# A change to a kernel

A Trainium2 kernel in raw Bass. Each change is traced through the code before it is run; then its result is given, and at the end why.

## The inputs

From the reference program:

~~~python
kernel_name = 'mk_perceiver_d1_seqx_r8_eab2a7'
~~~

The reference program's inputs, by name, type and shape:

~~~text
x: float32 [1, 128, 512]
ctx_4096: float32 [1, 2048, 512]
L0_attn_w_qkv: float32 [6144, 512]
L0_attn_w_dense: float32 [512, 4096]
L0_ffn_W_gate: float16 [1792, 512]
L0_ffn_W_up: float16 [1792, 512]
L0_ffn_W_down: float16 [512, 1792]
~~~

## The kernel

This version passes the check below. Parts that the changes do not touch are left out, as marked.

~~~python
from contextlib import ExitStack
import concourse.bass as bass
from concourse import mybir
ALU = mybir.AluOpType
ACT = mybir.ActivationFunctionType
AX_X = mybir.AxisListType.X
F32 = mybir.dt.float32
F32R = mybir.dt.float32r
F16 = mybir.dt.float16
BF16 = mybir.dt.bfloat16
U32 = mybir.dt.uint32
P = 128
TB = 4
RAW_SLOTS = 6
EARLY_SLOTS = 3
AHEAD = 4
WT_SLOTS = 12
TP_BANKS = 3
TURN_SLOTS = 4
TURN_LEAD, HIGH_LEAD, LOW_LEAD = 6, 4, 4
LOW_SHARE = 3
DRAIN = 12
ATT_SLOTS = 4
LAST_P, LAST_V = 3, 1
LEAD = 3
EPS = 1e-5
MASKED = -1e30
def plan_blocks(n_ctx, n_kv, n_q):
    blocks = [("ctx", i) for i in range(n_ctx)]
    others = [(kind, i) for i in range(n_kv) for kind in "kv"]
    assert len(others) == AHEAD
    for g in range(AHEAD):
        blocks += [others[g], ("q", g)]
    for g in range(AHEAD, n_q):
        blocks += [("dense", g - AHEAD), ("q", g)]
    return blocks + [("dense", g) for g in range(n_q - AHEAD, n_q)]
def perceiver_layer_kernel(nc: bass.Bass, x, ctx_in, w_qkv, w_dense, w_gate, w_up, w_down, out):
    _, S, D = x.shape
    SK = ctx_in.shape[1]
    HD = w_dense.shape[1]
    M = w_gate.shape[0]
    DH = 128
    KVD = (w_qkv.shape[0] - HD) // 2
    KVH = KVD // DH
    G = HD // KVD
    BW = TB * P
    assert S == P and D == BW and G == TB and SK % BW == 0 and M % (4 * 64) == 0
    SCALE = float(DH) ** -0.5
    NCTX, NKV, NQ = SK // BW, KVD // BW, HD // BW
    BLOCKS = plan_blocks(NCTX, NKV, NQ)
    NB = len(BLOCKS)
    EARLY_BLOCKS = RAW_SLOTS + EARLY_SLOTS
    NU = NB * TB
# ... lines 54 to 60 left out
    PC_IN = D // 4 // 64
    PC_DN = M // 4 // 64
    JG, JD = M // 32, D // 32
    NF = -(-PC_DN // 2)
    with ExitStack() as ctx:
        def sb(name, shape, dt=F32):
            return ctx.enter_context(nc.sbuf_tensor(name, shape, dt))
        def sem(name):
            return ctx.enter_context(nc.semaphore(name))
        raw = sb("raw", [P, RAW_SLOTS, TB, BW])
        wt_hi = sb("wt_hi", [P, WT_SLOTS, BW], F32R)
# ... lines 72 to 74 left out
        x_sb = sb("x_sb", [P, D])
        x1_sb = sb("x1_sb", [P, D])
        xn_sb = sb("xn_sb", [P, D])
        xT_hi = sb("xT_hi", [P, TB, P], F32R)
        xT_lo = sb("xT_lo", [P, TB, P], F32R)
        kT = sb("kT", [P, KVH, P])
        v_hi = sb("v_hi", [P, KVH, P], F32R)
        v_lo = sb("v_lo", [P, KVH, P], F32R)
        qk_sb = sb("qk_sb", [P, BW])
# ... lines 84 to 86 left out
        pT_lo = sb("pT_lo", [P, G * P], F32R)
        aT_hi = sb("aT_hi", [P, ATT_SLOTS, G, P], F32R)
        aT_lo = sb("aT_lo", [P, ATT_SLOTS, G, P], F32R)
        ident = sb("ident", [P, P])
        ident_b = sb("ident_b", [P, P], BF16)
        mask = sb("mask", [P, G, P], BF16)
        stats = sb("stats", [P, 3, 6])
        mv = sb("mv", [P, 3, 2])
        rstd = sb("rstd", [P, 3])
        var_eps = sb("var_eps", [P, 3])
        minus_half = sb("minus_half", [P, 1])
        x_max = sb("x_max", [P, NCTX])
        x_negmax = sb("x_negmax", [P, 2])
        x_sum = sb("x_sum", [P, NCTX])
        x_tot = sb("x_tot", [P, 2])
# ... lines 102 to 107 left out
        xpT_sb = flat[:, SK:2 * SK].rearrange("p (b n) -> p b n", b=NCTX)
        early = flat[:, 2 * SK:2 * SK + EARLY_SLOTS * TB * BW].rearrange("p (s t n) -> p s t n", s=EARLY_SLOTS, t=TB)
        def raw_slot(b):
            if b < EARLY_BLOCKS:
                return b, (raw[:, b] if b < RAW_SLOTS else early[:, b - RAW_SLOTS]), None
            s = (b - EARLY_BLOCKS) % RAW_SLOTS
            return s, raw[:, s], (b - EARLY_BLOCKS if b < EARLY_BLOCKS + RAW_SLOTS else b - RAW_SLOTS)
        def raw_count(b):
            before = raw_slot(b)[2]
            parts = 4 if by_dve[TB * b] else 0 if b == 0 else 1
            return 16 * parts + (0 if before is None else raw_count(before))
        GROW = M * 2
# ... lines 120 to 122 left out
        x2_sb, out_sb = area[:, 0:D], area[:, D:2 * D]
        x3T_hi, x3T_lo = (area[:, n * D:n * D + D // 2].bitcast(F16).rearrange("p (c t) -> p c t", c=TB)
                          for n in (2, 3))
        silu_sb = [area[:, (4 + f) * D:(5 + f) * D] for f in range(NF)]
        h_sb = [area[:, (8 + f) * D:(9 + f) * D] for f in range(NF)]
        assert 12 * D <= down_at and 2 * PC_DN + 2 * NF <= 2 * WT_SLOTS and 2 * NF <= WT_SLOTS
        down_w = [wt_hi[:, k] if k < WT_SLOTS else wt_lo[:, 2 * NF + k - WT_SLOTS] for k in range(2 * PC_DN)]
        hT_hi, hT_lo = wt_lo[:, 0:NF], wt_lo[:, NF:2 * NF]
        bank = [ctx.enter_context(nc.psum_tensor(f"bank{i}", [P, BW], F32)) for i in range(8)]
        tp = bank[0:TP_BANKS]
        x_scores = bank[3:3 + NCTX]
        x_out = bank[7]
        scores, xpose, att_out, dense = bank[4:8]
        def proj_bank(n):
            return dense if n % 2 == 0 and n < 2 * NKV + AHEAD else bank[3]
        raw_landed = [sem(f"raw_landed{i}") for i in range(EARLY_BLOCKS)]
        ctx0_landed = [sem(f"ctx0_landed{c}") for c in range(TB)]
        x_landed = sem("x_landed")
# ... lines 141 to 145 left out
        hi_ready = sem("hi_ready")
        turned_hi_ready = sem("turned_hi_ready")
        shared_lo_ready = sem("shared_lo_ready")
        lo_ready = sem("lo_ready")
        turned_lo_ready = sem("turned_lo_ready")
        unit_used = sem("unit_used")
        var_ready = sem("var_ready")
        rstd_ready = sem("rstd_ready")
        norm_ready = sem("norm_ready")
        xpose_ready = sem("xpose_ready")
        normT_hi_ready = sem("normT_hi_ready")
        normT_lo_ready = sem("normT_lo_ready")
        qkT_ready = sem("qkT_ready")
# ... lines 159 to 162 left out
        x_pv_done = sem("x_pv_done")
        qk_copied = sem("qk_copied")
        v_hi_ready = sem("v_hi_ready")
        v_lo_ready = sem("v_lo_ready")
# ... lines 167 to 177 left out
        dve_done = sem("dve_done")
# ... lines 179 to 188 left out
        result_ready = sem("result_ready")
        def block_src(kind, i):
            if kind == "dense":
                return w_dense[:, i * BW:(i + 1) * BW].rearrange("(t p) n -> p t n", p=P)
            return ctx_in[0][i * BW:(i + 1) * BW].rearrange("(t p) n -> p t n", p=P)
        def wait_lo(eng, u):
            signal = shared_lo_ready if shared[u] else turned_lo_ready if by_dve[u] else lo_ready
            eng.wait_ge(signal, nth_low[u] + 1)
        def quadrant_src(kind, i, q):
            rows = {"q": w_qkv[0:HD], "k": w_qkv[HD:HD + KVD], "v": w_qkv[HD + KVD:]}[kind]
            return rows[i * BW:(i + 1) * BW, q * P:(q + 1) * P].rearrange("(j b) d -> b j d", b=32)
        def wait_block_used(eng, b):
            if by_dve[TB * b]:
                eng.wait_ge(unit_turned, nth[TB * b + TB - 1] + 1)
            else:
                eng.wait_ge(unit_transposed, nth[TB * b + TB - 1] + 1)
# ... lines 205 to 209 left out
        ffn_ops = [j // s for j, s in zip(ffn_j, ffn_step_j)]
        def ffn_view(w, part):
            return ffn_wt[:, w, :].bitcast(F16).rearrange("p (c n h) -> p c n h", c=ffn_pc[w], h=2)[part]
        PROJ = [k for k in BLOCKS if k[0] in "kvq"]
        QK = [k for k in PROJ if k[0] != "v"]
        COPY, XPOSE, SCORE, INVERSE, PROBS, VALUES = range(6)
# ... lines 216 to 227 left out
                due_by = last_unit["dense", k[1]] - TB + 1
                when[k, PROBS] = min(when[k, SCORE] + 7, due_by - LAST_P)
                when[k, VALUES] = min(when[k, PROBS] + 3, due_by - LAST_V)
        X_AHEAD = NCTX * TB + TURN_SLOTS
        PV_AHEAD = NCTX * TB + WT_SLOTS
        STEPS = range(NCTX * TB, NU)
        def ahead(step, lead):
            return max(step + lead + 1, PV_AHEAD + lead - HIGH_LEAD + (step - STEPS[0]) * DRAIN // 16)
        N_LN = 2
        def due(step, stage):
            return [k for k in PROJ if when.get((k, stage)) == step]
        ffn_at = {TB * (NB - 9) + n: (0, n) for n in range(ffn_ops[0])}
        ffn_at |= {TB * (NB - 6) + n: (1, n) for n in range(ffn_ops[1])}
        ffn_at |= {TB * NB - ffn_ops[2] + n: (2, n) for n in range(ffn_ops[2])}
        FFN_AT = EARLY_BLOCKS + RAW_SLOTS
# ... lines 243 to 248 left out
        def _(sp):
            sp.dma_start(x_sb[:], x[0]).then_inc(x_landed, 16)
            def load_ffn(w, i):
                pc = ffn_pc[w]
                dst = ffn_raw[w].bitcast(F16).rearrange("p (j d) -> p j d", j=ffn_j[w])
                src = ffn_dram[w][:, i * pc * 64:(i + 1) * pc * 64].rearrange("(j b) d -> b j d", b=32)
                sp.dma_start(dst[32 * i:32 * i + 32], src).then_inc(ffn_landed[w], 16)
            for b, (kind, i) in enumerate(BLOCKS):
                slot, dst, old = raw_slot(b)
                if old is not None and BLOCKS[old][0] == "ctx":
                    sp.wait_ge(x_pv_done, old + 1)
                elif old is not None:
                    wait_block_used(sp, old)
                if 0 <= b - FFN_AT < 8:
                    load_ffn(*divmod(b - FFN_AT, 4))
                if b == NB - 1:
                    for past in (NB - 6, NB - 5):
                        wait_block_used(sp, past)
                    for q in range(4):
                        load_ffn(2, q)
                if by_dve[TB * b]:
                    for q in (0, 2, 1, 3):
                        part = dst[32 * q:32 * q + 32].rearrange("p t n -> p (t n)").rearrange("p (j d) -> p j d", d=P)
                        sp.dma_start(part, quadrant_src(kind, i, q)).then_inc(raw_landed[slot], 16)
                    continue
                src = block_src(kind, i)
                if b == 0:
                    for c in range(TB):
                        s = slice(c * P, (c + 1) * P)
                        sp.dma_start(dst[:, :, s], src[:, :, s]).then_inc(ctx0_landed[c], 16)
                else:
                    sp.dma_start(dst, src).then_inc(raw_landed[slot], 16)
            sp.wait_ge(result_ready, 1)
            sp.dma_start(out[0], out_sb).then_inc(out_stored, 16)
            sp.wait_ge(out_stored, 16)
        CONSTS = 7
        @block.gpsimd
        def _(pool):
            def inverse_root(k):
                pool.wait_ge(var_ready, k + 1)
                nc.gpsimd.tensor_tensor(rstd[:, k:k + 1], var_eps[:, k:k + 1], minus_half[:],
                                        ALU.pow).then_inc(rstd_ready, 1)
            nc.gpsimd.memset(minus_half[:], -0.5).then_inc(consts_ready, 1)
            nc.gpsimd.memset(ident[:], 0.0).then_inc(consts_ready, 1)
# ... lines 293 to 301 left out
            def lows_to(n):
                for u in range(done[0], min(n, NU)):
                    if by_dve[u] and not shared[u]:
                        pool.wait_ge(turned_hi_ready, nth[u] + 1)
                        nc.gpsimd.tensor_tensor(wt_lo[:, u % WT_SLOTS, :], turned[:, nth[u] % TURN_SLOTS, :],
                                                wt_hi[:, u % WT_SLOTS, :].bitcast(F32),
                                                ALU.subtract).then_inc(turned_lo_ready, 1)
                done[0] = max(done[0], min(n, NU))
# ... lines 310 to 322 left out
        def _(pe):
            done = [0]
            def transposes_to(n):
                for u in range(done[0], min(n, NU)):
                    if by_dve[u]:
                        continue
                    b, c = divmod(u, TB)
                    slot, src, _ = raw_slot(b)
                    tp_bank = tp[nth[u] % TP_BANKS]
                    if b == 0:
                        pe.wait_ge(ctx0_landed[c], 16)
                    elif c == 0:
                        pe.wait_ge(raw_landed[slot], raw_count(b))
                    if nth[u] >= TP_BANKS:
                        wait_lo(pe, tp_units[nth[u] - TP_BANKS])
                    for t in range(TB):
                        last = nc.tensor.transpose(tp_bank[:, t * P:(t + 1) * P],
                                                   src[:, t, c * P:(c + 1) * P], ident[:])
                    last.then_inc(unit_transposed, 1)
                done[0] = max(done[0], min(n, NU))
            def transpose4(dst, tile_of, signal):
                for t in range(TB):
                    last = nc.tensor.transpose(dst[:, t * P:(t + 1) * P], tile_of(t), ident[:])
                last.then_inc(signal, 1)
            def left(n):
                kind, i = PROJ[n]
                if kind == "v":
                    pe.wait_ge(v_lo_ready, i + 1)
                else:
                    pe.wait_ge(qk_copied, QK.index(PROJ[n]) + 1)
            def product(u):
                b, c = divmod(u, TB)
# ... lines 355 to 360 left out
                        pe.wait_ge(aT_lo_ready, i + 1)
                    if first:
                        left(2 * NKV + AHEAD - 2)
                elif kind == "ctx":
                    hi, lo, dst = xT_hi[:, c, :], xT_lo[:, c, :], x_scores[i]
                    if u == 0:
                        pe.wait_ge(normT_lo_ready, 1)
                else:
                    n = PROJ.index((kind, i))
                    hi, lo, dst = xT_hi[:, c, :], xT_lo[:, c, :], proj_bank(n)
                    if c == 0 and n == 0:
                        pe.wait_ge(normT_lo_ready, 2)
                    elif c == 0 and n >= 2:
                        left(n - 1 if proj_bank(n) is proj_bank(n - 1) else n - 2)
                wait_lo(pe, u)
                w_hi, w_lo = wt_hi[:, u % WT_SLOTS, :], wt_lo[:, u % WT_SLOTS, :]
                nc.tensor.matmul(dst[:], hi, w_hi, start=first, stop=False)
                nc.tensor.matmul(dst[:], hi, w_lo, start=False, stop=False)
                nc.tensor.matmul(dst[:], lo, w_hi, start=False, stop=final).then_inc(unit_used, 1)
            pe.wait_ge(consts_ready, CONSTS)
            transposes_to(1)
            pe.wait_ge(norm_ready, 1)
            transpose4(bank[7], lambda t: xn_sb[:, t * P:(t + 1) * P], xpose_ready)
            for u in range(NCTX * TB):
                transposes_to(u + LEAD + 1)
                product(u)
            for b in range(NCTX):
                pe.wait_ge(x_exp_ready, b + 1)
                transpose4(x_scores[b], lambda t: xp_sb[:, b, t * P:(t + 1) * P], x_pT_ready)
            for b in range(NCTX):
                pe.wait_ge(x_pT_copied, b + 1)
                for t in range(TB):
                    mm = nc.tensor.matmul(x_out[:], xpT_sb[:, b, t * P:(t + 1) * P], raw[:, b, t, :],
                                          start=(b == 0 and t == 0), stop=(b == NCTX - 1 and t == TB - 1))
                mm.then_inc(x_pv_done, 1)
            pe.wait_ge(norm_ready, 2)
            transpose4(xpose, lambda t: xn_sb[:, t * P:(t + 1) * P], xpose_ready)
            transposed = {"qk": 0, "probs": 0}
            def xpose_left():
                if transposed["qk"] > 0:
                    pe.wait_ge(qkT_ready, transposed["qk"])
                if transposed["probs"] > 0:
                    pe.wait_ge(pT_lo_ready, transposed["probs"])
            def transpose_qk(j):
                pe.wait_ge(qk_copied, j + 1)
                xpose_left()
                transposed["qk"] += 1
                transpose4(xpose, lambda t: qk_sb[:, t * P:(t + 1) * P], xpose_ready)
            def score(g):
                pe.wait_ge(qkT_ready, QK.index(("q", g)) + 1)
                if g >= 1:
                    pe.wait_ge(exp_ready, G * g)
                nc.tensor.matmul(scores[:], ident_b[:], mask[:].rearrange("p g t -> p (g t)"),
                                 start=True, stop=False)
                for h in range(G):
                    s = slice(h * P, (h + 1) * P)
                    mm = nc.tensor.matmul(scores[:, s], qT[:, s], kT[:, g, :], start=False, stop=(h == G - 1))
                mm.then_inc(scored, 1)
            def transpose_probs(g):
                pe.wait_ge(probs_ready, g + 1)
                xpose_left()
                transposed["probs"] += 1
                transpose4(xpose, lambda t: p_sb[:, t, :], pT_ready)
            def values(g):
                pe.wait_ge(pT_lo_ready, g + 1)
                if g % TB == 0:
                    pe.wait_ge(v_lo_ready, g // TB + 1)
                if g >= 1:
                    pe.wait_ge(aT_lo_ready, g)
                nc.tensor.matmul(att_out[:], v_hi[:, g, :], pT_hi[:], start=True, stop=False)
                nc.tensor.matmul(att_out[:], v_hi[:, g, :], pT_lo[:], start=False, stop=False)
                nc.tensor.matmul(att_out[:], v_lo[:, g, :], pT_hi[:], start=False, stop=True).then_inc(att_ready, 1)
            for step in STEPS:
                transposes_to(step + LEAD + 1)
# ... lines 435 to 446 left out
                product(step)
            pe.wait_ge(norm_ready, 3)
            xpose_left()
            transpose4(xpose, lambda t: xn_sb[:, t * P:(t + 1) * P], xpose_ready)
            def gate_up(f):
                n = 64 * groups[f]
                if f == 0:
                    pe.wait_ge(normT_lo_ready, 3)
                    for w in range(2):
                        pe.wait_ge(ffn_wt_ready[w], ffn_ops[w])
                if f == NF - 1:
                    pe.wait_ge(h_ready, 1)
                for w, dst, signal in ((0, gate_bank[f], gate_ready), (1, up_bank[f], up_ready)):
                    view = ffn_wt[:, w, :].bitcast(F16).rearrange("p (c i m h) -> p c i m h", c=PC_IN, i=4, h=2)
                    for c in range(TB):
                        mv_w = view[:, c // 2, :, 128 * f:128 * f + n, c % 2]
                        o = dst[:, 0:4 * n].rearrange("p (i m) -> p i m", i=4)
                        nc.tensor.matmul(o, x3T_hi[:, c, :], mv_w, start=(c == 0), stop=False)
                        mm = nc.tensor.matmul(o, x3T_lo[:, c, :], mv_w, start=False, stop=(c == TB - 1))
                    mm.then_inc(signal, 1)
            def transpose_h(f):
                pe.wait_ge(h_ready, f + 1)
                if f >= 2:
                    pe.wait_ge(hT_lo_ready, f - 1)
                for t in range(2 * groups[f]):
                    last = nc.tensor.transpose(hT_bank[f][:, t * P:(t + 1) * P], h_sb[f][:, t * P:(t + 1) * P], ident[:])
                last.then_inc(hT_ready, 1)
            def down(f):
                pe.wait_ge(hT_lo_ready, f + 1)
                for t in range(2 * groups[f]):
                    k = 4 * f + t
                    pe.wait_ge(down_w_ready, k + 1)
                    nc.tensor.matmul(x_out[:], hT_hi[:, f, t * P:(t + 1) * P], down_w[k], start=(k == 0), stop=False)
                    mm = nc.tensor.matmul(x_out[:], hT_lo[:, f, t * P:(t + 1) * P], down_w[k], start=False,
                                          stop=(k == 2 * PC_DN - 1))
                if f == NF - 1:
                    mm.then_inc(down_done, 1)
            for f in range(NF + 2):
                if f < NF:
                    gate_up(f)
# ... lines 487 to 491 left out
        def _(act):
            done = [0]
            def high(u, src, signal):
                if u >= WT_SLOTS:
                    act.wait_ge(unit_used, u - WT_SLOTS + 1)
                nc.scalar.activation(wt_hi[:, u % WT_SLOTS, :], src, ACT.Copy).then_inc(signal, 1)
            def highs_to(n):
                for u in range(done[0], min(n, NU)):
                    if not by_dve[u]:
                        act.wait_ge(unit_transposed, nth[u] + 1)
                        high(u, tp[nth[u] % TP_BANKS][:], hi_ready)
                done[0] = max(done[0], min(n, NU))
            turns_done = [0]
            def turned_highs_to(n):
                for u in range(turns_done[0], min(n, NU)):
                    if by_dve[u]:
                        act.wait_ge(unit_turned, nth[u] + 1)
                        high(u, turned[:, nth[u] % TURN_SLOTS, :], turned_hi_ready)
                turns_done[0] = max(turns_done[0], min(n, NU))
            highs_to(1)
            act.wait_ge(xpose_ready, 1)
            nc.scalar.activation(xT_hi[:].rearrange("p c t -> p (c t)"), bank[7][:], ACT.Copy).then_inc(normT_hi_ready, 1)
            for u in range(NCTX * TB):
                highs_to(u + LEAD + 1)
            act.wait_ge(x_negmax_ready, 1)
            for b in range(NCTX):
                nc.scalar.activation(xp_sb[:, b, :], x_scores[b][:], ACT.Exp, bias=x_negmax[:, 0:1],
                                     accum_out=x_sum[:, b:b + 1]).then_inc(x_exp_ready, 1)
            turned_highs_to(PV_AHEAD)
            act.wait_ge(xpose_ready, 2)
            nc.scalar.activation(xT_hi[:].rearrange("p c t -> p (c t)"), xpose[:], ACT.Copy).then_inc(normT_hi_ready, 1)
            for step in STEPS:
                for kind, i in due(step, COPY):
                    act.wait_ge(unit_used, last_unit[kind, i] + 1)
                    src = proj_bank(PROJ.index((kind, i)))
                    if kind == "v":
                        nc.scalar.activation(v_hi[:, TB * i:TB * i + TB, :].rearrange("p h e -> p (h e)"), src[:],
                                             ACT.Copy).then_inc(v_hi_ready, 1)
                    else:
                        j = QK.index((kind, i))
                        act.wait_ge(xpose_ready, N_LN + j)
                        nc.scalar.activation(qk_sb[:], src[:], ACT.Copy).then_inc(qk_copied, 1)
                highs_to(step + LEAD + 1)
                for kind, i in due(step, XPOSE):
                    if kind == "v":
                        continue
                    act.wait_ge(xpose_ready, N_LN + QK.index((kind, i)) + 1)
                    if kind == "k":
                        dst = kT[:, TB * i:TB * i + TB, :].rearrange("p h t -> p (h t)")
                    else:
                        dst = qT[:]
                        if i >= 1:
                            act.wait_ge(scored, i)
                    nc.scalar.activation(dst, xpose[:], ACT.Copy).then_inc(qkT_ready, 1)
                for kind, i in due(step, SCORE):
                    if kind != "q":
                        continue
                    act.wait_ge(negmax_ready, i + 1)
                    if i >= 1:
                        act.wait_ge(pT_ready, i)
                    for h in range(G):
                        nc.scalar.activation(p_sb[:, h, :], scores[:, h * P:(h + 1) * P], ACT.Exp,
                                             bias=s_negmax[:, i, h:h + 1], scale=SCALE,
                                             accum_out=s_sum[:, i, h:h + 1]).then_inc(exp_ready, 1)
                for kind, i in due(step, PROBS):
                    if kind != "q":
                        continue
                    act.wait_ge(pT_ready, i + 1)
                    if i >= 1:
                        act.wait_ge(att_ready, i)
                    nc.scalar.activation(pT_hi[:], xpose[:], ACT.Copy).then_inc(pT_hi_ready, 1)
                for kind, i in due(step, VALUES):
                    if kind != "q":
                        continue
                    act.wait_ge(att_ready, i + 1)
                    if i >= ATT_SLOTS:
                        act.wait_ge(unit_used, last_unit["dense", i - ATT_SLOTS] + 1)
                    nc.scalar.activation(aT_hi[:, i % ATT_SLOTS].rearrange("p h t -> p (h t)"), att_out[:],
                                         ACT.Copy).then_inc(aT_hi_ready, 1)
                turned_highs_to(ahead(step, HIGH_LEAD))
            act.wait_ge(xpose_ready, N_LN + len(QK) + 1)
# ... lines 573 to 576 left out
            def down_weights(k0, k1):
                for k in range(k0, min(k1, 2 * PC_DN)):
                    nc.scalar.activation(down_w[k], view[:, k // 2, k % 2, :], ACT.Copy).then_inc(down_w_ready, 1)
# ... lines 580 to 591 left out
        def _(dve):
            chain = [0]
            def link(ins):
                chain[0] += 1
                ins.then_inc(dve_done, 1)
                dve.wait_ge(dve_done, chain[0])
            done = [0]
            turns_done = [0]
            def turns_to(n):
                for u in range(turns_done[0], min(n, NU)):
                    if not by_dve[u]:
                        continue
                    b, c = divmod(u, TB)
                    slot, src, _ = raw_slot(b)
                    if c == 0:
                        dve.wait_ge(raw_landed[slot], raw_count(b))
                    if nth[u] >= TURN_SLOTS:
                        wait_lo(dve, turned_units[nth[u] - TURN_SLOTS])
                    part = src.rearrange("p t n -> p (t n)").rearrange("p (j d) -> p j d", d=P)[:, :, 32 * c:32 * c + 32]
                    nc.vector.transpose(turned[:, nth[u] % TURN_SLOTS, :].rearrange("p (j b) -> p j b", b=32),
                                        part).then_inc(unit_turned, 1)
                turns_done[0] = max(turns_done[0], min(n, NU))
            def low(u, src):
                nc.vector.tensor_tensor(wt_lo[:, u % WT_SLOTS, :], src, wt_hi[:, u % WT_SLOTS, :].bitcast(F32),
                                        ALU.subtract).then_inc(shared_lo_ready if by_dve[u] else lo_ready, 1)
            def lows_to(n):
                for u in range(done[0], min(n, NU)):
                    if not by_dve[u]:
                        dve.wait_ge(hi_ready, nth[u] + 1)
                        low(u, tp[nth[u] % TP_BANKS][:])
                done[0] = max(done[0], min(n, NU))
            shared_done = [0]
            def shared_lows_to(n):
                for u in range(shared_done[0], min(n, NU)):
                    if shared[u]:
                        dve.wait_ge(turned_hi_ready, nth[u] + 1)
                        low(u, turned[:, nth[u] % TURN_SLOTS, :])
                shared_done[0] = max(shared_done[0], min(n, NU))
            def paired(v, c):
                return v.rearrange("p (i c a h) -> p c h i a", i=4, c=c, h=2)
            def chunked(v, c):
                return v.rearrange("p (c h i a) -> p c h i a", c=c, h=2, i=4)
            def norm(k, src):
                link(nc.vector.bn_stats(stats[:, k, :], src))
                link(nc.vector.bn_aggr(mv[:, k, :], stats[:, k, :]))
                nc.vector.tensor_scalar(var_eps[:, k:k + 1], mv[:, k, 1:2], EPS, None, ALU.add).then_inc(var_ready, 1)
                dve.wait_ge(rstd_ready, k + 1)
                parts = [(xn_sb[:], src)]
                if k == 1:
                    parts = [(xn_sb[:].rearrange("p (c i a) -> p c i a", c=TB, i=4),
                              src.rearrange("p (i c a) -> p c i a", i=4, c=TB))]
                if k == 2:
                    parts = [(chunked(xn_sb[:], PC_IN)[:, c], paired(src, PC_IN)[:, c]) for c in range(PC_IN)]
                for dst, part in parts:
                    last = nc.vector.tensor_scalar(dst, part, mv[:, k, 0:1], rstd[:, k:k + 1], ALU.subtract, ALU.mult)
                last.then_inc(norm_ready, 1)
            def ffn_transpose(w, n):
                if n == 0:
                    dve.wait_ge(ffn_landed[w], 64)
                    if w >= 1:
                        dve.wait_ge(ffn_wt_ready[w - 1], ffn_ops[w - 1])
                j0, j1 = n * ffn_step_j[w], (n + 1) * ffn_step_j[w]
                pc = ffn_pc[w]
                src = ffn_raw[w].bitcast(U32)[:, j0 * pc * 32:j1 * pc * 32]
                dst = ffn_wt[:, w, :].bitcast(U32).rearrange("p (c j b) -> p j c b", c=pc, b=32)[:, j0:j1]
                nc.vector.transpose(dst, src.rearrange("p (j c a) -> p j c a", c=pc, a=32)).then_inc(ffn_wt_ready[w], 1)
            dve.wait_ge(x_landed, 16)
            norm(0, x_sb[:])
            lows_to(1)
            dve.wait_ge(normT_hi_ready, 1)
            nc.vector.tensor_tensor(xT_lo[:].rearrange("p c t -> p (c t)"), bank[7][:],
                                    xT_hi[:].rearrange("p c t -> p (c t)").bitcast(F32),
                                    ALU.subtract).then_inc(normT_lo_ready, 1)
            for u in range(NCTX * TB):
                lows_to(u + LEAD + 1)
                if u % TB == TB - 1:
                    b = u // TB
                    dve.wait_ge(unit_used, u + 1)
                    nc.vector.tensor_reduce(x_max[:, b:b + 1], x_scores[b][:], AX_X, ALU.max).then_inc(dve_done, 1)
                    chain[0] += 1
            dve.wait_ge(dve_done, chain[0])
            link(nc.vector.tensor_reduce(x_negmax[:, 1:2], x_max[:], AX_X, ALU.max))
            nc.vector.tensor_scalar(x_negmax[:, 0:1], x_negmax[:, 1:2], -1.0, None, ALU.mult).then_inc(x_negmax_ready, 1)
            turns_to(X_AHEAD)
            for b in range(NCTX):
                dve.wait_ge(x_pT_ready, b + 1)
                nc.vector.tensor_copy(xpT_sb[:, b, :], x_scores[b][:]).then_inc(x_pT_copied, 1)
            link(nc.vector.tensor_reduce(x_tot[:, 0:1], x_sum[:], AX_X, ALU.add))
            link(nc.vector.reciprocal(x_tot[:, 1:2], x_tot[:, 0:1]))
            for u in range(X_AHEAD, PV_AHEAD):
                shared_lows_to(u - TURN_SLOTS + 1)
                turns_to(u + 1)
            shared_lows_to(PV_AHEAD)
            dve.wait_ge(x_pv_done, NCTX)
            link(nc.vector.scalar_tensor_tensor(out=x1_sb[:], in0=x_out[:], scalar=x_tot[:, 1:2], in1=x_sb[:],
                                                op0=ALU.mult, op1=ALU.add))
            norm(1, x1_sb[:])
            dve.wait_ge(normT_hi_ready, 2)
            nc.vector.tensor_tensor(xT_lo[:].rearrange("p c t -> p (c t)"), xpose[:],
                                    xT_hi[:].rearrange("p c t -> p (c t)").bitcast(F32),
                                    ALU.subtract).then_inc(normT_lo_ready, 1)
            for step in STEPS:
                lows_to(step + LEAD + 1)
                for kind, i in due(step, COPY):
                    if kind == "v":
                        dve.wait_ge(v_hi_ready, i + 1)
                        s = slice(TB * i, TB * i + TB)
                        nc.vector.tensor_tensor(v_lo[:, s, :].rearrange("p h e -> p (h e)"),
                                                proj_bank(PROJ.index((kind, i)))[:],
                                                v_hi[:, s, :].rearrange("p h e -> p (h e)").bitcast(F32),
                                                ALU.subtract).then_inc(v_lo_ready, 1)
                for kind, i in due(step, SCORE):
                    if kind != "q":
                        continue
                    dve.wait_ge(scored, i + 1)
                    link(nc.vector.tensor_reduce(s_max[:, i, :], scores[:].rearrange("p (g t) -> p g t", g=G),
                                                 AX_X, ALU.max))
                    nc.vector.tensor_scalar(s_negmax[:, i, :], s_max[:, i, :], -SCALE, None,
                                            ALU.mult).then_inc(negmax_ready, 1)
                if step in ffn_at:
                    ffn_transpose(*ffn_at[step])
                for kind, i in due(step, INVERSE):
                    if kind != "q":
                        continue
                    dve.wait_ge(exp_ready, G * (i + 1))
                    nc.vector.reciprocal(s_inv[:, i, :], s_sum[:, i, :]).then_inc(inv_ready, 1)
                for kind, i in due(step, PROBS):
                    if kind != "q":
                        continue
                    dve.wait_ge(pT_hi_ready, i + 1)
                    nc.vector.tensor_tensor(pT_lo[:], xpose[:], pT_hi[:].bitcast(F32), ALU.subtract)\
                        .then_inc(pT_lo_ready, 1)
                for kind, i in due(step, VALUES):
                    if kind != "q":
                        continue
                    dve.wait_ge(aT_hi_ready, i + 1)
                    nc.vector.tensor_tensor(aT_lo[:, i % ATT_SLOTS].rearrange("p h t -> p (h t)"), att_out[:],
                                            aT_hi[:, i % ATT_SLOTS].rearrange("p h t -> p (h t)").bitcast(F32),
                                            ALU.subtract).then_inc(aT_lo_ready, 1)
                turns_to(ahead(step, TURN_LEAD))
                shared_lows_to(ahead(step, LOW_LEAD))
            dve.wait_ge(unit_used, NU)
            link(nc.vector.tensor_tensor(x2_sb, dense[:], x1_sb[:], ALU.add))
            norm(2, x2_sb)
            dve.wait_ge(normT_hi_ready, 3)
            nc.vector.tensor_tensor(x3T_lo.rearrange("p c t -> p (c t)"), xpose[:],
                                    x3T_hi.rearrange("p c t -> p (c t)"), ALU.subtract).then_inc(normT_lo_ready, 1)
            for f in range(NF + 1):
                if f < NF:
                    n = 256 * groups[f]
                    dve.wait_ge(silu_ready, f + 1)
                    dve.wait_ge(up_ready, f + 1)
                    c = groups[f]
                    for k in range(c):
                        last = nc.vector.tensor_tensor(chunked(h_sb[f][:, 0:n], c)[:, k],
                                                       paired(up_bank[f][:, 0:n], c)[:, k],
                                                       paired(silu_sb[f][:, 0:n], c)[:, k], ALU.mult)
                    last.then_inc(h_ready, 1)
                if f >= 1:
                    n = 256 * groups[f - 1]
                    dve.wait_ge(hT_hi_ready, f)
                    nc.vector.tensor_tensor(hT_lo[:, f - 1, 0:n], hT_bank[f - 1][:, 0:n],
                                            hT_hi[:, f - 1, 0:n].bitcast(F32), ALU.subtract).then_inc(hT_lo_ready, 1)
            dve.wait_ge(down_done, 1)
            nc.vector.tensor_tensor(out_sb, x_out[:], x2_sb, ALU.add).then_inc(result_ready, 1)
_INS = ["x", "ctx_4096", "L0_attn_w_qkv", "L0_attn_w_dense", "L0_ffn_W_gate", "L0_ffn_W_up", "L0_ffn_W_down"]
def kernel(**inputs):
    import numpy as np
    import concourse.bacc as bacc
    from concourse.bass_utils import run_bass_kernel_spmd
    nc = bacc.Bacc("TRN2", target_bir_lowering=False, num_devices=1)
    arrays, args = {}, []
    for name in _INS:
        a = np.ascontiguousarray(inputs[name])
        arrays[f"in_{name}"] = a
        args.append(nc.dram_tensor(f"in_{name}", a.shape, mybir.dt.from_np(a.dtype), kind="ExternalInput").ap())
    out = nc.dram_tensor("out", inputs["x"].shape, F32, kind="ExternalOutput").ap()
    perceiver_layer_kernel(nc, *args, out)
    r = run_bass_kernel_spmd(nc, [arrays], core_ids=[0])
    return r.results[0]["out"]
~~~

## The check

Each version is built for the chip and then run in the instruction-level simulator with its race detector on. The run must end, and the outputs must be finite and agree with the reference within bounds. A version can fail by a data race, a semaphore race, a deadlock, NaN or inf, wrong values, a read of memory that it has not written, or a refusal by the build. The simulator fills memory that was never written with NaN and refuses most reads of bytes that still belong to an earlier tile.

## Change 1, to the kernel above

~~~diff
--- before.py
+++ after.py
@@ -90,7 +90,7 @@
         ident = sb("ident", [P, P])
         ident_b = sb("ident_b", [P, P], BF16)
         mask = sb("mask", [P, G, P], BF16)
-        stats = sb("stats", [P, 3, 6])
+        stats = sb("stats", [P, 3, 2, 6])
         mv = sb("mv", [P, 3, 2])
         rstd = sb("rstd", [P, 3])
         var_eps = sb("var_eps", [P, 3])
@@ -149,6 +149,7 @@
         lo_ready = sem("lo_ready")
         turned_lo_ready = sem("turned_lo_ready")
         unit_used = sem("unit_used")
+        dense_half = sem("dense_half")
         var_ready = sem("var_ready")
         rstd_ready = sem("rstd_ready")
         norm_ready = sem("norm_ready")
@@ -231,6 +232,7 @@
         X_AHEAD = NCTX * TB + TURN_SLOTS
         PV_AHEAD = NCTX * TB + WT_SLOTS
         STEPS = range(NCTX * TB, NU)
+        AFTER_NORM = [0, NCTX]
         def ahead(step, lead):
             return max(step + lead + 1, PV_AHEAD + lead - HIGH_LEAD + (step - STEPS[0]) * DRAIN // 16)
         N_LN = 2
@@ -256,7 +258,7 @@
             for b, (kind, i) in enumerate(BLOCKS):
                 slot, dst, old = raw_slot(b)
                 if old is not None and BLOCKS[old][0] == "ctx":
-                    sp.wait_ge(x_pv_done, old + 1)
+                    sp.wait_ge(x_pv_done, old + 1 if old < NCTX - 1 else NCTX + 1)
                 elif old is not None:
                     wait_block_used(sp, old)
                 if 0 <= b - FFN_AT < 8:
@@ -364,19 +366,36 @@
                 elif kind == "ctx":
                     hi, lo, dst = xT_hi[:, c, :], xT_lo[:, c, :], x_scores[i]
                     if u == 0:
-                        pe.wait_ge(normT_lo_ready, 1)
+                        pe.wait_ge(normT_hi_ready, 1)
                 else:
                     n = PROJ.index((kind, i))
                     hi, lo, dst = xT_hi[:, c, :], xT_lo[:, c, :], proj_bank(n)
                     if c == 0 and n == 0:
-                        pe.wait_ge(normT_lo_ready, 2)
+                        pe.wait_ge(normT_hi_ready, 2)
                     elif c == 0 and n >= 2:
                         left(n - 1 if proj_bank(n) is proj_bank(n - 1) else n - 2)
                 wait_lo(pe, u)
                 w_hi, w_lo = wt_hi[:, u % WT_SLOTS, :], wt_lo[:, u % WT_SLOTS, :]
-                nc.tensor.matmul(dst[:], hi, w_hi, start=first, stop=False)
-                nc.tensor.matmul(dst[:], hi, w_lo, start=False, stop=False)
-                nc.tensor.matmul(dst[:], lo, w_hi, start=False, stop=final).then_inc(unit_used, 1)
+                if b in AFTER_NORM:
+                    nc.tensor.matmul(dst[:], hi, w_hi, start=first, stop=False)
+                    nc.tensor.matmul(dst[:], hi, w_lo, start=False, stop=False)
+                    if c == TB - 1:
+                        pe.wait_ge(normT_lo_ready, AFTER_NORM.index(b) + 1)
+                        for k in range(TB):
+                            w_hi = wt_hi[:, (u - c + k) % WT_SLOTS, :]
+                            nc.tensor.matmul(dst[:], xT_lo[:, k, :], w_hi, start=False,
+                                             stop=(k == TB - 1)).then_inc(unit_used, 1)
+                elif u == NU - 1:
+                    for n0 in (0, BW // 2):
+                        s = slice(n0, n0 + BW // 2)
+                        nc.tensor.matmul(dst[:, s], hi, w_hi[:, s], start=False, stop=False)
+                        nc.tensor.matmul(dst[:, s], hi, w_lo[:, s], start=False, stop=False)
+                        mm = nc.tensor.matmul(dst[:, s], lo, w_hi[:, s], start=False, stop=(n0 > 0))
+                        mm.then_inc(dense_half if n0 == 0 else unit_used, 1)
+                else:
+                    nc.tensor.matmul(dst[:], hi, w_hi, start=first, stop=False)
+                    nc.tensor.matmul(dst[:], hi, w_lo, start=False, stop=False)
+                    nc.tensor.matmul(dst[:], lo, w_hi, start=False, stop=final).then_inc(unit_used, 1)
             pe.wait_ge(consts_ready, CONSTS)
             transposes_to(1)
             pe.wait_ge(norm_ready, 1)
@@ -389,10 +408,12 @@
                 transpose4(x_scores[b], lambda t: xp_sb[:, b, t * P:(t + 1) * P], x_pT_ready)
             for b in range(NCTX):
                 pe.wait_ge(x_pT_copied, b + 1)
-                for t in range(TB):
-                    mm = nc.tensor.matmul(x_out[:], xpT_sb[:, b, t * P:(t + 1) * P], raw[:, b, t, :],
-                                          start=(b == 0 and t == 0), stop=(b == NCTX - 1 and t == TB - 1))
-                mm.then_inc(x_pv_done, 1)
+                halves = [slice(0, D)] if b < NCTX - 1 else [slice(0, D // 2), slice(D // 2, D)]
+                for s in halves:
+                    for t in range(TB):
+                        mm = nc.tensor.matmul(x_out[:, s], xpT_sb[:, b, t * P:(t + 1) * P], raw[:, b, t, s],
+                                              start=(b == 0 and t == 0), stop=(b == NCTX - 1 and t == TB - 1 and s is halves[-1]))
+                    mm.then_inc(x_pv_done, 1)
             pe.wait_ge(norm_ready, 2)
             transpose4(xpose, lambda t: xn_sb[:, t * P:(t + 1) * P], xpose_ready)
             transposed = {"qk": 0, "probs": 0}
@@ -451,18 +472,21 @@
             def gate_up(f):
                 n = 64 * groups[f]
                 if f == 0:
-                    pe.wait_ge(normT_lo_ready, 3)
+                    pe.wait_ge(normT_hi_ready, 3)
                     for w in range(2):
                         pe.wait_ge(ffn_wt_ready[w], ffn_ops[w])
                 if f == NF - 1:
                     pe.wait_ge(h_ready, 1)
                 for w, dst, signal in ((0, gate_bank[f], gate_ready), (1, up_bank[f], up_ready)):
                     view = ffn_wt[:, w, :].bitcast(F16).rearrange("p (c i m h) -> p c i m h", c=PC_IN, i=4, h=2)
-                    for c in range(TB):
-                        mv_w = view[:, c // 2, :, 128 * f:128 * f + n, c % 2]
-                        o = dst[:, 0:4 * n].rearrange("p (i m) -> p i m", i=4)
-                        nc.tensor.matmul(o, x3T_hi[:, c, :], mv_w, start=(c == 0), stop=False)
-                        mm = nc.tensor.matmul(o, x3T_lo[:, c, :], mv_w, start=False, stop=(c == TB - 1))
+                    o = dst[:, 0:4 * n].rearrange("p (i m) -> p i m", i=4)
+                    for part in (x3T_hi, x3T_lo):
+                        if f == 0 and w == 0 and part is x3T_lo:
+                            pe.wait_ge(normT_lo_ready, 3)
+                        for c in range(TB):
+                            mv_w = view[:, c // 2, :, 128 * f:128 * f + n, c % 2]
+                            mm = nc.tensor.matmul(o, part[:, c, :], mv_w, start=(part is x3T_hi and c == 0),
+                                                  stop=(part is x3T_lo and c == TB - 1))
                     mm.then_inc(signal, 1)
             def transpose_h(f):
                 pe.wait_ge(h_ready, f + 1)
@@ -523,14 +547,16 @@
             for step in STEPS:
                 for kind, i in due(step, COPY):
                     act.wait_ge(unit_used, last_unit[kind, i] + 1)
+                    if PROJ[0] == (kind, i):
+                        act.wait_ge(rstd_ready, 2)
                     src = proj_bank(PROJ.index((kind, i)))
                     if kind == "v":
                         nc.scalar.activation(v_hi[:, TB * i:TB * i + TB, :].rearrange("p h e -> p (h e)"), src[:],
-                                             ACT.Copy).then_inc(v_hi_ready, 1)
+                                             ACT.Copy, scale=rstd[:, 1:2]).then_inc(v_hi_ready, 1)
                     else:
                         j = QK.index((kind, i))
                         act.wait_ge(xpose_ready, N_LN + j)
-                        nc.scalar.activation(qk_sb[:], src[:], ACT.Copy).then_inc(qk_copied, 1)
+                        nc.scalar.activation(qk_sb[:], src[:], ACT.Copy, scale=rstd[:, 1:2]).then_inc(qk_copied, 1)
                 highs_to(step + LEAD + 1)
                 for kind, i in due(step, XPOSE):
                     if kind == "v":
@@ -631,15 +657,17 @@
                 return v.rearrange("p (i c a h) -> p c h i a", i=4, c=c, h=2)
             def chunked(v, c):
                 return v.rearrange("p (c h i a) -> p c h i a", c=c, h=2, i=4)
+            def half_stats(k, n, src):
+                nc.vector.bn_stats(stats[:, k, n, :], src[:, n * D // 2:(n + 1) * D // 2]).then_inc(dve_done, 1)
+                chain[0] += 1
+            def variance(k):
+                dve.wait_ge(dve_done, chain[0])
+                link(nc.vector.bn_aggr(mv[:, k, :], stats[:, k, :, :]))
+                nc.vector.tensor_scalar(var_eps[:, k:k + 1], mv[:, k, 1:2], EPS, None, ALU.add).then_inc(var_ready, 1)
             def norm(k, src):
-                link(nc.vector.bn_stats(stats[:, k, :], src))
-                link(nc.vector.bn_aggr(mv[:, k, :], stats[:, k, :]))
-                nc.vector.tensor_scalar(var_eps[:, k:k + 1], mv[:, k, 1:2], EPS, None, ALU.add).then_inc(var_ready, 1)
+                variance(k)
                 dve.wait_ge(rstd_ready, k + 1)
                 parts = [(xn_sb[:], src)]
-                if k == 1:
-                    parts = [(xn_sb[:].rearrange("p (c i a) -> p c i a", c=TB, i=4),
-                              src.rearrange("p (i c a) -> p c i a", i=4, c=TB))]
                 if k == 2:
                     parts = [(chunked(xn_sb[:], PC_IN)[:, c], paired(src, PC_IN)[:, c]) for c in range(PC_IN)]
                 for dst, part in parts:
@@ -656,6 +684,8 @@
                 dst = ffn_wt[:, w, :].bitcast(U32).rearrange("p (c j b) -> p j c b", c=pc, b=32)[:, j0:j1]
                 nc.vector.transpose(dst, src.rearrange("p (j c a) -> p j c a", c=pc, a=32)).then_inc(ffn_wt_ready[w], 1)
             dve.wait_ge(x_landed, 16)
+            for n in range(2):
+                half_stats(0, n, x_sb)
             norm(0, x_sb[:])
             lows_to(1)
             dve.wait_ge(normT_hi_ready, 1)
@@ -682,10 +712,18 @@
                 shared_lows_to(u - TURN_SLOTS + 1)
                 turns_to(u + 1)
             shared_lows_to(PV_AHEAD)
-            dve.wait_ge(x_pv_done, NCTX)
-            link(nc.vector.scalar_tensor_tensor(out=x1_sb[:], in0=x_out[:], scalar=x_tot[:, 1:2], in1=x_sb[:],
-                                                op0=ALU.mult, op1=ALU.add))
-            norm(1, x1_sb[:])
+            for n in range(2):
+                s = slice(n * D // 2, (n + 1) * D // 2)
+                dve.wait_ge(x_pv_done, NCTX + n)
+                link(nc.vector.scalar_tensor_tensor(out=x1_sb[:, s], in0=x_out[:, s], scalar=x_tot[:, 1:2],
+                                                    in1=x_sb[:, s], op0=ALU.mult, op1=ALU.add))
+                half_stats(1, n, x1_sb)
+            dve.wait_ge(dve_done, chain[0])
+            link(nc.vector.bn_aggr(mv[:, 1, :], stats[:, 1, :, :]))
+            nc.vector.tensor_scalar(xn_sb[:].rearrange("p (c i a) -> p c i a", c=TB, i=4),
+                                    x1_sb[:].rearrange("p (i c a) -> p c i a", i=4, c=TB),
+                                    mv[:, 1, 0:1], None, ALU.subtract).then_inc(norm_ready, 1)
+            nc.vector.tensor_scalar(var_eps[:, 1:2], mv[:, 1, 1:2], EPS, None, ALU.add).then_inc(var_ready, 1)
             dve.wait_ge(normT_hi_ready, 2)
             nc.vector.tensor_tensor(xT_lo[:].rearrange("p c t -> p (c t)"), xpose[:],
                                     xT_hi[:].rearrange("p c t -> p (c t)").bitcast(F32),
@@ -696,10 +734,11 @@
                     if kind == "v":
                         dve.wait_ge(v_hi_ready, i + 1)
                         s = slice(TB * i, TB * i + TB)
-                        nc.vector.tensor_tensor(v_lo[:, s, :].rearrange("p h e -> p (h e)"),
-                                                proj_bank(PROJ.index((kind, i)))[:],
-                                                v_hi[:, s, :].rearrange("p h e -> p (h e)").bitcast(F32),
-                                                ALU.subtract).then_inc(v_lo_ready, 1)
+                        nc.vector.scalar_tensor_tensor(
+                            out=v_lo[:, s, :].rearrange("p h e -> p (h e)"),
+                            in0=proj_bank(PROJ.index((kind, i)))[:], scalar=rstd[:, 1:2],
+                            in1=v_hi[:, s, :].rearrange("p h e -> p (h e)").bitcast(F32),
+                            op0=ALU.mult, op1=ALU.subtract).then_inc(v_lo_ready, 1)
                 for kind, i in due(step, SCORE):
                     if kind != "q":
                         continue
@@ -730,8 +769,14 @@
                                             ALU.subtract).then_inc(aT_lo_ready, 1)
                 turns_to(ahead(step, TURN_LEAD))
                 shared_lows_to(ahead(step, LOW_LEAD))
-            dve.wait_ge(unit_used, NU)
-            link(nc.vector.tensor_tensor(x2_sb, dense[:], x1_sb[:], ALU.add))
+            for n in range(2):
+                s = slice(n * D // 2, (n + 1) * D // 2)
+                if n == 0:
+                    dve.wait_ge(dense_half, 1)
+                else:
+                    dve.wait_ge(unit_used, NU)
+                link(nc.vector.tensor_tensor(x2_sb[:, s], dense[:, s], x1_sb[:, s], ALU.add))
+                half_stats(2, n, x2_sb)
             norm(2, x2_sb)
             dve.wait_ge(normT_hi_ready, 3)
             nc.vector.tensor_tensor(x3T_lo.rearrange("p c t -> p (c t)"), xpose[:],
~~~

### Trace

1. Hunks in order.
- `stats` becomes [P,3,2,6]; semaphore `dense_half` and list `AFTER_NORM = [0, NCTX]` are new.
- sync: the last ctx block's reuse waits for `x_pv_done` at NCTX+1.
- PE `product`: blocks 0 and NCTX defer their three-term "lo" products to c=3; unit NU-1 is split into column halves of `dense`.
- PE value product: the last ctx block is split into halves of `x_out`.
- PE `gate_up`: all hi terms, then all lo terms, with a later `normT_lo_ready` wait.
- ScalarE: `scale=rstd[:, 1:2]` on the q, k, v copies, and one `rstd_ready` wait.
- VectorE: half statistics; norm 1 only centres; `v_lo` is scaled; `x_out` and `dense` are read by halves.

2. Statistics. Does `bn_aggr` read half-written rows? `half_stats` increments `dve_done` and `chain[0]`; `variance(k)` begins with `dve.wait_ge(dve_done, chain[0])`. For k=0 the chain is 2 at that wait, and `link` raises it to 3 and waits. For k=1 each half's `link` waits before its `bn_stats`, and an explicit wait precedes `bn_aggr`. Both [P,6] rows are written, each from 256 of D=512 columns. Closed.

3. Block 0. Products 0, 1, 2 issue hi·hi and hi·lo with no increment. Product 3 waits `normT_lo_ready` 1, then issues four lo products from `wt_hi` slots 0..3, each incrementing `unit_used`: 1, 2, 3, 4. Can the delayed increments lock the loop? PE transposes up to unit 6 by then, and its waits are on lows of units up to 3. VectorE publishes `normT_lo_ready` before those lows and waits `unit_used` only at u=3, after `lows_to(7)`. ScalarE's `high` waits on `unit_used` only from u=12. No cycle.

4. Block NCTX. The bank list `x_scores = bank[3:3 + NCTX]` beside `x_out = bank[7]` allows NCTX up to 4; take 4, so units are 16..19. `ahead(18, 4)` is 28 + 24//16 = 29, so ScalarE may want `high(28)`, which needs `unit_used` 17. That value now comes only in product 19. Product 19 needs lows of 16..19, made before the steps within `PV_AHEAD` = 28, and `normT_lo_ready` 2, which VectorE gives before its step loop. The PE lines 435 to 446 are left out, but copies of this block wait for `unit_used` 20, so its follow-on work cannot precede product 19. Slot release is also right: increment k follows the last read of `wt_hi` slot k, and the `wt_lo` reads are earlier on PE. No lock appears in the printed lines.

5. Scale moved past the projection. Output rows are tokens, so a per-partition `rstd[:, 1:2]` restores the normalisation. Who orders the Pool write with the reads? ScalarE waits `rstd_ready` 2 at `PROJ[0]`. VectorE's `v_lo` waits `v_hi_ready`, incremented by a ScalarE copy after that wait. The formula is product·rstd − v_hi, with one PSUM tensor input and a pointer scalar in SBUF: legal. ScalarE accepts a [128,1] pointer scale. Values agree.

6. Norm 1 centring: `norm_ready` 2 follows the write of `xn_sb`, and `x1_sb` halves were both waited through `link`. `var_ready` 2 comes after; Pool's inverse does not gate the transpose any more. Closed by ScalarE's wait.

7. `gate_up`: the first gate product now starts after `normT_hi_ready` 3 while VectorE may be reading `xpose` (bank 5) for `x3T_lo`. Is `gate_bank[0]` bank 5? Its definition is left out, so no finding rests here.

8. Last-unit and value-product counts. `x_pv_done` totals (NCTX−1)+2 = 5; sync waits 5 and VectorE waits 4, then 5. `unit_used` ends at NU, because unit NU−1 increments it only in the second half; `dense_half` reaches 1. Start flags are false on both splits, so no `has_written` bits are cleared by them. Counts close.

9. Now banks. In the value product, PE for b=3 does four matmuls on `x_out[:, 0:256]`, increments to 4, then four on `x_out[:, 256:512]` without any wait. VectorE has `dve.wait_ge(x_pv_done, NCTX + n)`, so n=0 passes at 4 and `scalar_tensor_tensor` reads `in0=x_out[:, s]`, s = 0:256. `x_out` is `bank[7]`, [P,512] F32, 2 KiB: one bank, all four quadrants. So is the read ordered against the second-half writes? The bytes are disjoint: columns 0..255 against 256..511. But the bank × quadrant is the same. The Trainium skill's PSUM page says that a TensorE write against a VectorE read on one bank × quadrant raises `PSUM_COLLISION`, disjoint columns included, and that colliding reads mostly return wrong data. The page's rule is to guard by bank, not by address.

10. Does any other line hold PE back? Between `mm.then_inc(x_pv_done, 1)` for half 0 and the half 1 matmuls there is no `pe.wait_ge`; `raw` and `xpT_sb` are already there. VectorE may be late if `shared_lows_to(PV_AHEAD)` still runs, so overlap depends on timing, but nothing orders the pair. Before the change, VectorE waited `x_pv_done` for the whole accumulation.

11. The same in `product(NU-1)`: `dense_half` is raised after columns 0..255 of `dense` (also bank 7), and VectorE reads `dense[:, 0:256]` while three more matmuls write 256..511. Here VectorE is normally idle at that wait, so overlap is likely.

12. Ranking. Counts, values and waits hold. The fault met is an unordered VectorE read and TensorE write in bank 7, first in the value product and again at the last dense unit. It is a bank conflict rather than a byte overlap, so a remaining doubt is whether the detector flags disjoint columns. The forecast is a data race by PSUM bank conflict at `x_out`.

Verdict before the run: it fails with a data race (chance of passing: 42 in 100).

### Result

The version failed with a data race.

~~~text
PsumBankConflict: PSUM bank conflict (core 0): DVE READ(bank7) and the earlier PE WRITE(bank7) both use PSUM bank 7, partitions 0-31, and nothing orders them: the earlier instruction is PE instruction #149 and engine DVE is only synchronized with PE instructions through #148.
Prior Instruction I-458 :  PE Matmult out=[dt.float32@bank7_set+256:[[512, 128], [1, 256]]] in=[dt.float32@raw_set+6400:[[12288, 128], [1, 256]], dt.float32@ffn_wt_set+3584:[[10752, 128], [1, 128]]] start_tensor_calc=False stop_tensor_calc=False tile_size=(128, 128) tile_position=(0, 0) 
Current Instruction I-1912 : DVE TensorScalarPtr wait:S[x_pv_done]>=4 out=[dt.float32@x1_sb_set:[[512, 128], [1, 256]]] in=[dt.float32@bank7_set:[[512, 128], [1, 256]], dt.float32@x_tot_set+1:[[2, 128], [1, 1]], dt.float32@x_sb_set:[[512, 128], [1, 256]]] op0=AluOpType.mult reverse0=False op1=AluOpType.add reverse1=False apply_transpose=False is_tensor_scalar_addr=False is_scalar_tensor_tensor=True is_tensor_tensor_scan=False negate_second_output=False  update:S[dve_done]++1
~~~

## Trying a fix

Step 9 found this fault: DVE I-1912 passes `x_pv_done>=4` and reads `bank7`, while PE I-458, instruction #149 beyond synchronized #148, writes columns from 256. Step 11 names the twin at `dense_half`. Each early half needs a bank that PE has finished writing.

~~~diff
--- before.py
+++ after.py
@@ -387,10 +387,11 @@
                                              stop=(k == TB - 1)).then_inc(unit_used, 1)
                 elif u == NU - 1:
-                    for n0 in (0, BW // 2):
-                        s = slice(n0, n0 + BW // 2)
-                        nc.tensor.matmul(dst[:, s], hi, w_hi[:, s], start=False, stop=False)
-                        nc.tensor.matmul(dst[:, s], hi, w_lo[:, s], start=False, stop=False)
-                        mm = nc.tensor.matmul(dst[:, s], lo, w_hi[:, s], start=False, stop=(n0 > 0))
-                        mm.then_inc(dense_half if n0 == 0 else unit_used, 1)
+                    s = slice(0, BW // 2)
+                    nc.tensor.matmul(dst[:, s], hi, w_lo[:, s], start=False, stop=False)
+                    nc.tensor.matmul(dst[:, s], lo, w_hi[:, s], start=False, stop=False)
+                    nc.tensor.matmul(dst[:], hi, w_hi, start=False, stop=True).then_inc(dense_half, 1)
+                    s = slice(BW // 2, BW)
+                    nc.tensor.matmul(att_out[:, s], hi, w_lo[:, s], start=True, stop=False)
+                    nc.tensor.matmul(att_out[:, s], lo, w_hi[:, s], start=False, stop=True).then_inc(unit_used, 1)
                 else:
                     nc.tensor.matmul(dst[:], hi, w_hi, start=first, stop=False)
@@ -409,10 +410,11 @@
             for b in range(NCTX):
                 pe.wait_ge(x_pT_copied, b + 1)
-                halves = [slice(0, D)] if b < NCTX - 1 else [slice(0, D // 2), slice(D // 2, D)]
-                for s in halves:
+                for n, dst in enumerate((x_out, x_scores[0])):
+                    s = slice(n * D // 2, (n + 1) * D // 2)
                     for t in range(TB):
-                        mm = nc.tensor.matmul(x_out[:, s], xpT_sb[:, b, t * P:(t + 1) * P], raw[:, b, t, s],
-                                              start=(b == 0 and t == 0), stop=(b == NCTX - 1 and t == TB - 1 and s is halves[-1]))
-                    mm.then_inc(x_pv_done, 1)
+                        mm = nc.tensor.matmul(dst[:, s], xpT_sb[:, b, t * P:(t + 1) * P], raw[:, b, t, s],
+                                              start=(b == 0 and t == 0), stop=(b == NCTX - 1 and t == TB - 1))
+                    if n == 1 or b == NCTX - 1:
+                        mm.then_inc(x_pv_done, 1)
             pe.wait_ge(norm_ready, 2)
             transpose4(xpose, lambda t: xn_sb[:, t * P:(t + 1) * P], xpose_ready)
@@ -716,5 +718,5 @@
                 s = slice(n * D // 2, (n + 1) * D // 2)
                 dve.wait_ge(x_pv_done, NCTX + n)
-                link(nc.vector.scalar_tensor_tensor(out=x1_sb[:, s], in0=x_out[:, s], scalar=x_tot[:, 1:2],
+                link(nc.vector.scalar_tensor_tensor(out=x1_sb[:, s], in0=(x_out, x_scores[0])[n][:, s], scalar=x_tot[:, 1:2],
                                                     in1=x_sb[:, s], op0=ALU.mult, op1=ALU.add))
                 half_stats(1, n, x1_sb)
@@ -774,7 +776,8 @@
                 if n == 0:
                     dve.wait_ge(dense_half, 1)
-                else:
+                link(nc.vector.tensor_tensor(x2_sb[:, s], dense[:, s], x1_sb[:, s], ALU.add))
+                if n == 1:
                     dve.wait_ge(unit_used, NU)
-                link(nc.vector.tensor_tensor(x2_sb[:, s], dense[:, s], x1_sb[:, s], ALU.add))
+                    link(nc.vector.tensor_tensor(x2_sb[:, s], att_out[:, s], x2_sb[:, s], ALU.add))
                 half_stats(2, n, x2_sb)
             norm(2, x2_sb)
~~~

Value halves use banks 7 and 3; bank 3 is free after `x_pT_copied` 1. The last dense unit finishes bank 7 before `dense_half`, then puts two remaining terms in `att_out`, likely released by `aT_lo_ready`, and VectorE adds them. Counts stay NCTX+1 and NU. Risks are left-out aliases of `x2_sb` and the earlier `gate_up` start, whose bank may meet the `xpose` read. The printed order favours a pass. Chance of passing: 77 in 100.

The patched version passed the check.

The run confirms that the ordering now satisfies the check in both places; the patched version was not run on a chip. The patch cures the fault: the value halves end in banks 7 and 3, and VectorE reads `dense` only after PE's last write there. It keeps both early reads, but leaves only two matmuls after `dense_half` and adds one VectorE addition. The release of `att_out` rested partly on left-out lines.

## Why change 1 failed

The rule comes from the message and the Trainium skill's PSUM page: two engines on one bank × quadrant must be ordered, whatever the columns. Before the change, VectorE waited for `x_pv_done` at NCTX and `unit_used` at NU, each raised after PE's last matmul into the bank.

A run on a chip would go wrong wherever the two accesses overlap in time: the page measured errors and wrong reads even at disjoint columns (not run here).

The trace in hindsight. The verdict was right. Steps 9 and 10 decided it.

Step 1 calls the deferred "lo" products three-term. Only the third matmul of each unit, lo·hi, is deferred, as step 3 has it.

Step 3 is wrong in "before those lows": VectorE runs `lows_to(1)` before publishing `normT_lo_ready`, so the low of unit 0 comes earlier; the lows of units 1 to 3 follow. Its conclusion is unaffected.

Step 4 took NCTX as 4 and left lines 435 to 446 open; the wait `x_pv_done>=4` at n=0 now confirms 4. Step 7 made no finding, because `gate_bank` is left out of the printed code; the patched version keeps that earlier start and passed. Step 11's idle VectorE was a guess, and its pair was not reported in the failing run; the patched version moves the last terms for columns 256 to 511 to `att_out`.

The result settles step 12's doubt: disjoint columns are flagged.

To carry over. When a PSUM result is released to VectorE or ScalarE in parts while TensorE continues, check that TensorE's remaining writes either go to another bank or quadrant than the one being read, or are ordered after that read. A semaphore raised between two parts of one bank × quadrant does not order the read against the later writes, even where the columns are disjoint.
